# Shorter lag between row products and transposes on the tensor engine, and finer row batches for the layer-norm statistics

A Trainium2 kernel in raw Bass, reviewed for correctness before it was run.

## The reference

~~~python
import numpy as np
import jax
import jax.numpy as jnp
def _softmax(x, axis=-1):
    return jax.nn.softmax(x, axis=axis)
def _gelu(x):
    return jax.nn.gelu(x, approximate=True)
def _silu(x):
    return jax.nn.silu(x)
def _sigmoid(x):
    return jax.nn.sigmoid(x)
def _layernorm(x, axis=-1, eps=1e-05):
    m = jnp.mean(x, axis=axis, keepdims=True)
    v = jnp.var(x, axis=axis, keepdims=True)
    return (x - m) / jnp.sqrt(v + eps)
def _scatter_add(tgt, idx, src, axis=0):
    return tgt.at[idx].add(src)
def _segment_sum(src, seg, n):
    return jax.ops.segment_sum(src, seg, n)
kernel_name = 'mk_vit_tower_d2_tok_img1024_r4_2649e9'
def setup_inputs(seed: int=0):
    np.random.seed(seed)
    _w = jnp.asarray
    def _rec_inputs():
        import jax
        import jax.numpy as jnp
        _rk = jax.random.key(seed)
        x = -0.00016672 + 0.999947 * jax.random.normal(jax.random.fold_in(_rk, 1), (16, 3, 96, 96), jnp.float32)
        return x
    x = _rec_inputs()
    def _L0_tok_setup():
        import jax, jax.numpy as jnp
        import numpy as np
        IMG = 96
        PATCH = 16
        C_IN = 3
        EMBED = 256
        NPH = IMG // PATCH
        NUM_PATCHES = NPH * NPH
        PATCH_DIM = PATCH * PATCH * C_IN
        key = jax.random.key(seed)
        k_x, k_w, k_b, k_cls, k_pos = jax.random.split(key, 5)
        x = jax.random.normal(k_x, (64, C_IN, IMG, IMG), dtype=jnp.float32)
        W = jax.random.normal(k_w, (EMBED, PATCH_DIM), dtype=jnp.float32) * (1.0 / np.sqrt(PATCH_DIM))
        b = jax.random.normal(k_b, (EMBED,), dtype=jnp.float32) * 0.01
        cls_token = jax.random.normal(k_cls, (1, 1, EMBED), dtype=jnp.float32) * 0.02
        pos_embed = jax.random.normal(k_pos, (1, NUM_PATCHES + 1, EMBED), dtype=jnp.float32) * 0.02
        return {'x': x, 'W': W, 'b': b, 'cls_token': cls_token, 'pos_embed': pos_embed}
    _L0_tok_all = _L0_tok_setup()
    _L0_tok_in = {k: v for k, v in _L0_tok_all.items() if k in ('W', 'b', 'cls_token', 'pos_embed')}
    del _L0_tok_all
    def _L0_attn_setup():
        import jax, jax.numpy as jnp
        import numpy as np
        B, T, C = (64, 64, 256)
        N_HEAD, HEAD_SIZE, KV_RANK = (16, 64, 128)
        BLOCK_SIZE = 64
        key = jax.random.key(seed)
        ks = jax.random.split(key, 5)
        HD = N_HEAD * HEAD_SIZE
        def init(k, shape):
            fan_in = shape[0]
            bound = 1.0 / np.sqrt(fan_in)
            return jax.random.uniform(k, shape, jnp.float32, -bound, bound)
        return {'x': jax.random.normal(ks[0], (B, T, C), jnp.float32), 'w_kv_down': init(ks[1], (C, KV_RANK)), 'w_kv_up': init(ks[2], (KV_RANK, 2 * HD)), 'w_q': init(ks[3], (C, HD)), 'w_out': init(ks[4], (HD, C))}
    _L0_attn_all = _L0_attn_setup()
    _L0_attn_in = {k: v for k, v in _L0_attn_all.items() if k in ('w_kv_down', 'w_kv_up', 'w_q', 'w_out')}
    del _L0_attn_all
    def _L0_ffn_setup():
        import jax, jax.numpy as jnp
        import numpy as np
        CAPACITY = 2
        B, S, D, E, I = (4, 1024, 256, 8, 1024)
        key = jax.random.key(seed)
        k0, k1, k2, k3, k4 = jax.random.split(key, 5)
        x = jax.random.normal(k0, (B, S, D), dtype=jnp.float32)
        gate_w = jax.random.normal(k1, (E, D), dtype=jnp.float32) * 0.006
        w_gate = jax.random.normal(k2, (E, I, D), dtype=jnp.float32) * (1.0 / np.sqrt(D))
        w_up = jax.random.normal(k3, (E, I, D), dtype=jnp.float32) * (1.0 / np.sqrt(D))
        w_down = jax.random.normal(k4, (E, D, I), dtype=jnp.float32) * (1.0 / np.sqrt(I))
        return {'x': x, 'gate_w': gate_w, 'w_gate': w_gate, 'w_up': w_up, 'w_down': w_down}
    _L0_ffn_all = _L0_ffn_setup()
    _L0_ffn_in = {k: v for k, v in _L0_ffn_all.items() if k in ('gate_w', 'w_gate', 'w_up', 'w_down')}
    del _L0_ffn_all
    def _L1_attn_setup():
        import jax, jax.numpy as jnp
        import numpy as np
        B, T, D = (1, 512, 256)
        H, DH, DV, DF = (16, 64, 64, 1024)
        EPS_LN = 1e-05
        EPS_DEN = 1e-06
        def _layernorm(x, g, b):
            m = jnp.mean(x, axis=-1, keepdims=True)
            v = jnp.mean((x - m) ** 2, axis=-1, keepdims=True)
            return (x - m) / jnp.sqrt(v + EPS_LN) * g + b
        def _phi(x):
            return jax.nn.elu(x) + 1.0
        def _linear_attention(x, Wq, Wk, Wv, Wo):
            b, t, d = x.shape
            Q = _phi((x @ Wq).reshape(b, t, H, DH)).transpose(0, 2, 1, 3)
            K = _phi((x @ Wk).reshape(b, t, H, DH)).transpose(0, 2, 1, 3)
            V = (x @ Wv).reshape(b, t, H, DV).transpose(0, 2, 1, 3)
            KV = jnp.einsum('bhti,bhtj->bhtij', K, V)
            S = jnp.cumsum(KV, axis=2)
            z = jnp.cumsum(K, axis=2)
            num = jnp.einsum('bhti,bhtij->bhtj', Q, S)
            den = jnp.maximum(jnp.einsum('bhti,bhti->bht', Q, z), EPS_DEN)[..., None]
            out = (num / den).transpose(0, 2, 1, 3).reshape(b, t, H * DV)
            return out @ Wo
        key = jax.random.key(seed)
        ks = jax.random.split(key, 8)
        s = 0.02
        return {'x': jax.random.normal(ks[0], (B, T, D), dtype=jnp.float32), 'ln1_g': jnp.ones((D,), jnp.float32), 'ln1_b': jnp.zeros((D,), jnp.float32), 'Wq': jax.random.normal(ks[1], (D, H * DH), jnp.float32) * s, 'Wk': jax.random.normal(ks[2], (D, H * DH), jnp.float32) * s, 'Wv': jax.random.normal(ks[3], (D, H * DV), jnp.float32) * s, 'Wo': jax.random.normal(ks[4], (H * DV, D), jnp.float32) * s, 'ln2_g': jnp.ones((D,), jnp.float32), 'ln2_b': jnp.zeros((D,), jnp.float32), 'Wf1': jax.random.normal(ks[5], (D, DF), jnp.float32) * s, 'Wf2': jax.random.normal(ks[6], (DF, D), jnp.float32) * s}
    _L1_attn_all = _L1_attn_setup()
    _L1_attn_in = {k: v for k, v in _L1_attn_all.items() if k in ('ln1_g', 'ln1_b', 'Wq', 'Wk', 'Wv', 'Wo', 'ln2_g', 'ln2_b', 'Wf1', 'Wf2')}
    del _L1_attn_all
    def _L1_ffn_setup():
        import jax, jax.numpy as jnp
        import numpy as np
        DIM = 256
        HIDDEN = 512
        N_EXPERTS = 8
        TOP_K = 2
        EPS = 1e-06
        def rms_norm(x, scale, eps=EPS):
            ms = jnp.mean(jnp.square(x.astype(jnp.float32)), axis=-1, keepdims=True)
            s = scale.astype(jnp.float32) * jax.lax.rsqrt(ms + eps)
            return x * s.astype(x.dtype)
        def moe_linear(xf, ids, W):
            E = W.shape[0]
            out = jnp.zeros((xf.shape[0], W.shape[1]), dtype=xf.dtype)
            for e in range(E):
                out = out + jnp.where((ids == e)[:, None], xf @ W[e].T, 0.0)
            return out
        key = jax.random.key(seed)
        k1, k2, k3, k4 = jax.random.split(key, 4)
        x = jax.random.normal(k1, (4, 1024, DIM), dtype=jnp.float32)
        norm_scale = jnp.ones((DIM,), dtype=jnp.float32)
        w_router = jax.random.normal(k2, (N_EXPERTS, DIM), dtype=jnp.float32) / np.sqrt(DIM)
        lim_up = np.sqrt(6.0 / (DIM + 2 * HIDDEN))
        w_up = jax.random.uniform(k3, (N_EXPERTS, 2 * HIDDEN, DIM), dtype=jnp.float32, minval=-lim_up, maxval=lim_up)
        lim_dn = np.sqrt(6.0 / (HIDDEN + DIM))
        w_down = jax.random.uniform(k4, (N_EXPERTS, DIM, HIDDEN), dtype=jnp.float32, minval=-lim_dn, maxval=lim_dn)
        return {'x': x, 'norm_scale': norm_scale, 'w_router': w_router, 'w_up': w_up, 'w_down': w_down}
    _L1_ffn_all = _L1_ffn_setup()
    _L1_ffn_in = {k: v for k, v in _L1_ffn_all.items() if k in ('norm_scale', 'w_router', 'w_up', 'w_down')}
    del _L1_ffn_all
    return {'x': x, 'L0_tok_W': _L0_tok_in['W'], 'L0_tok_b': _L0_tok_in['b'], 'L0_tok_cls_token': _L0_tok_in['cls_token'], 'L0_tok_pos_embed': _L0_tok_in['pos_embed'], 'L0_attn_w_kv_down': _L0_attn_in['w_kv_down'], 'L0_attn_w_kv_up': _L0_attn_in['w_kv_up'], 'L0_attn_w_q': _L0_attn_in['w_q'], 'L0_attn_w_out': _L0_attn_in['w_out'], 'L0_ffn_gate_w': _L0_ffn_in['gate_w'], 'L0_ffn_w_gate': _L0_ffn_in['w_gate'], 'L0_ffn_w_up': _L0_ffn_in['w_up'], 'L0_ffn_w_down': _L0_ffn_in['w_down'], 'L1_attn_ln1_g': _L1_attn_in['ln1_g'], 'L1_attn_ln1_b': _L1_attn_in['ln1_b'], 'L1_attn_Wq': _L1_attn_in['Wq'], 'L1_attn_Wk': _L1_attn_in['Wk'], 'L1_attn_Wv': _L1_attn_in['Wv'], 'L1_attn_Wo': _L1_attn_in['Wo'], 'L1_attn_ln2_g': _L1_attn_in['ln2_g'], 'L1_attn_ln2_b': _L1_attn_in['ln2_b'], 'L1_attn_Wf1': _L1_attn_in['Wf1'], 'L1_attn_Wf2': _L1_attn_in['Wf2'], 'L1_ffn_norm_scale': _L1_ffn_in['norm_scale'], 'L1_ffn_w_router': _L1_ffn_in['w_router'], 'L1_ffn_w_up': _L1_ffn_in['w_up'], 'L1_ffn_w_down': _L1_ffn_in['w_down']}
def reference(x, L0_tok_W, L0_tok_b, L0_tok_cls_token, L0_tok_pos_embed, L0_attn_w_kv_down, L0_attn_w_kv_up, L0_attn_w_q, L0_attn_w_out, L0_ffn_gate_w, L0_ffn_w_gate, L0_ffn_w_up, L0_ffn_w_down, L1_attn_ln1_g, L1_attn_ln1_b, L1_attn_Wq, L1_attn_Wk, L1_attn_Wv, L1_attn_Wo, L1_attn_ln2_g, L1_attn_ln2_b, L1_attn_Wf1, L1_attn_Wf2, L1_ffn_norm_scale, L1_ffn_w_router, L1_ffn_w_up, L1_ffn_w_down):
    import jax
    import jax.numpy as jnp
    def _L0_tok_ref(x, W, b, cls_token, pos_embed):
        import jax, jax.numpy as jnp
        import numpy as np
        IMG = 96
        PATCH = 16
        C_IN = 3
        EMBED = 256
        NPH = IMG // PATCH
        NUM_PATCHES = NPH * NPH
        PATCH_DIM = PATCH * PATCH * C_IN
        B, C, H, Wd = x.shape
        nph, npw = (H // PATCH, Wd // PATCH)
        patches = x.reshape(B, C, nph, PATCH, npw, PATCH)
        patches = patches.transpose(0, 2, 4, 1, 3, 5)
        patches = patches.reshape(B, nph * npw, C * PATCH * PATCH)
        proj = jnp.einsum('bnd,ed->bne', patches, W) + b
        cls = jnp.broadcast_to(cls_token, (B, 1, cls_token.shape[-1]))
        out = jnp.concatenate([cls, proj], axis=1) + pos_embed
        return out
    def _L0_attn_ref(x, w_kv_down, w_kv_up, w_q, w_out):
        import jax, jax.numpy as jnp
        import numpy as np
        B, T, C = (64, 64, 256)
        N_HEAD, HEAD_SIZE, KV_RANK = (16, 64, 128)
        BLOCK_SIZE = 64
        Bx, Tx, Cx = x.shape
        HD = N_HEAD * HEAD_SIZE
        latent_kv = x @ w_kv_down
        kv = latent_kv @ w_kv_up
        k, v = (kv[..., :HD], kv[..., HD:])
        k = k.reshape(Bx, Tx, N_HEAD, HEAD_SIZE)
        v = v.reshape(Bx, Tx, N_HEAD, HEAD_SIZE)
        q = (x @ w_q).reshape(Bx, Tx, N_HEAD, HEAD_SIZE)
        scale = HEAD_SIZE ** (-0.5)
        att = jnp.einsum('bqhd,bkhd->bhqk', q, k) * scale
        causal = jnp.tril(jnp.ones((Tx, Tx), dtype=bool))
        att = jnp.where(causal, att, -jnp.inf)
        att = jax.nn.softmax(att, axis=-1)
        y = jnp.einsum('bhqk,bkhd->bqhd', att, v)
        y = y.reshape(Bx, Tx, HD)
        return y @ w_out
    def _L0_ffn_ref(x, gate_w, w_gate, w_up, w_down):
        import jax, jax.numpy as jnp
        import numpy as np
        CAPACITY = 2
        B, S, D = x.shape
        E = gate_w.shape[0]
        k = S // E * CAPACITY
        logits = jnp.einsum('bsd,ed->bse', x, gate_w)
        affinity = jax.nn.softmax(logits, axis=-1)
        affinity = jnp.transpose(affinity, (0, 2, 1))
        gating, idx = jax.lax.top_k(affinity, k)
        bidx = jnp.arange(B)[:, None, None]
        x_in = x[bidx, idx]
        h = jax.nn.silu(jnp.einsum('bekd,eid->beki', x_in, w_gate)) * jnp.einsum('bekd,eid->beki', x_in, w_up)
        x_e = jnp.einsum('beki,edi->bekd', h, w_down)
        out = jnp.zeros_like(x).at[bidx, idx].add(gating[..., None] * x_e)
        return out
    def _L1_attn_ref(x, ln1_g, ln1_b, Wq, Wk, Wv, Wo, ln2_g, ln2_b, Wf1, Wf2):
        import jax, jax.numpy as jnp
        import numpy as np
        B, T, D = (1, 512, 256)
        H, DH, DV, DF = (16, 64, 64, 1024)
        EPS_LN = 1e-05
        EPS_DEN = 1e-06
        def _layernorm(x, g, b):
            m = jnp.mean(x, axis=-1, keepdims=True)
            v = jnp.mean((x - m) ** 2, axis=-1, keepdims=True)
            return (x - m) / jnp.sqrt(v + EPS_LN) * g + b
        def _phi(x):
            return jax.nn.elu(x) + 1.0
        def _linear_attention(x, Wq, Wk, Wv, Wo):
            b, t, d = x.shape
            Q = _phi((x @ Wq).reshape(b, t, H, DH)).transpose(0, 2, 1, 3)
            K = _phi((x @ Wk).reshape(b, t, H, DH)).transpose(0, 2, 1, 3)
            V = (x @ Wv).reshape(b, t, H, DV).transpose(0, 2, 1, 3)
            KV = jnp.einsum('bhti,bhtj->bhtij', K, V)
            S = jnp.cumsum(KV, axis=2)
            z = jnp.cumsum(K, axis=2)
            num = jnp.einsum('bhti,bhtij->bhtj', Q, S)
            den = jnp.maximum(jnp.einsum('bhti,bhti->bht', Q, z), EPS_DEN)[..., None]
            out = (num / den).transpose(0, 2, 1, 3).reshape(b, t, H * DV)
            return out @ Wo
        x = x + _linear_attention(_layernorm(x, ln1_g, ln1_b), Wq, Wk, Wv, Wo)
        h = _layernorm(x, ln2_g, ln2_b)
        x = x + jax.nn.gelu(h @ Wf1, approximate=False) @ Wf2
        return x
    def _L1_ffn_ref(x, norm_scale, w_router, w_up, w_down):
        import jax, jax.numpy as jnp
        import numpy as np
        DIM = 256
        HIDDEN = 512
        N_EXPERTS = 8
        TOP_K = 2
        EPS = 1e-06
        def rms_norm(x, scale, eps=EPS):
            ms = jnp.mean(jnp.square(x.astype(jnp.float32)), axis=-1, keepdims=True)
            s = scale.astype(jnp.float32) * jax.lax.rsqrt(ms + eps)
            return x * s.astype(x.dtype)
        def moe_linear(xf, ids, W):
            E = W.shape[0]
            out = jnp.zeros((xf.shape[0], W.shape[1]), dtype=xf.dtype)
            for e in range(E):
                out = out + jnp.where((ids == e)[:, None], xf @ W[e].T, 0.0)
            return out
        B, S, D = x.shape
        skip = x
        xn = rms_norm(x, norm_scale)
        scores = (xn @ w_router.T).astype(jnp.float32)
        scores_topk, idx = jax.lax.top_k(scores, TOP_K)
        weights = jax.nn.softmax(scores_topk, axis=-1)
        xf = jnp.broadcast_to(xn[..., None, :], (B, S, TOP_K, D)).reshape(-1, D)
        ids = idx.reshape(-1)
        up = moe_linear(xf, ids, w_up)
        u, gate = jnp.split(up, 2, axis=-1)
        h = u * jax.nn.silu(gate)
        down = moe_linear(h, ids, w_down)
        down = down.reshape(B, S, TOP_K, D)
        out = jnp.sum(down * weights[..., None].astype(down.dtype), axis=-2)
        return out + skip
    h = _L0_tok_ref(x, L0_tok_W, L0_tok_b, L0_tok_cls_token, L0_tok_pos_embed)
    h = h + _L0_attn_ref(_layernorm(h, axis=-1), L0_attn_w_kv_down, L0_attn_w_kv_up, L0_attn_w_q, L0_attn_w_out)
    h = h + _L0_ffn_ref(_layernorm(h, axis=-1), L0_ffn_gate_w, L0_ffn_w_gate, L0_ffn_w_up, L0_ffn_w_down)
    h = h + _L1_attn_ref(_layernorm(h, axis=-1), L1_attn_ln1_g, L1_attn_ln1_b, L1_attn_Wq, L1_attn_Wk, L1_attn_Wv, L1_attn_Wo, L1_attn_ln2_g, L1_attn_ln2_b, L1_attn_Wf1, L1_attn_Wf2)
    h = h + _L1_ffn_ref(_layernorm(h, axis=-1), L1_ffn_norm_scale, L1_ffn_w_router, L1_ffn_w_up, L1_ffn_w_down)
    return h
_drawn_inputs = setup_inputs
def setup_inputs(seed=0):
    import zlib
    import numpy as np
    out = dict(_drawn_inputs(seed))
    spreads = {'L1_attn_ln1_g': (1.0, 0.6),
     'L1_attn_ln1_b': (0.0, 0.698),
     'L1_attn_ln2_g': (1.0, 0.6),
     'L1_attn_ln2_b': (0.0, 0.8),
     'L1_ffn_norm_scale': (1.0, 0.2)}
    factors = {'L0_tok_b': 2.84, 'L0_attn_w_q': 2.692, 'L1_attn_Wq': 8.0, 'L1_attn_Wk': 8.0}
    for name, (base, spread) in spreads.items():
        noise = np.random.default_rng([zlib.crc32(name.encode()), seed]).standard_normal(out[name].shape)
        drawn = base * np.exp(spread * noise) if base else spread * noise
        out[name] = jnp.asarray(drawn.astype(out[name].dtype))
    for name, factor in factors.items():
        out[name] = (out[name] * factor).astype(out[name].dtype)
    return out
~~~

## The kernel before

This version passed the check below.

Parts that the change does not touch are left out, as marked.

~~~python
from contextlib import ExitStack
import concourse.bass as bass
from concourse import mybir
ALU = mybir.AluOpType
ACT = mybir.ActivationFunctionType
AXX = mybir.AxisListType.X
F32 = mybir.dt.float32
F32R = mybir.dt.float32r
BF16 = mybir.dt.bfloat16
U32 = mybir.dt.uint32
P = 128
IMAGES, D, SEQ = 16, 256, 37
TOK = IMAGES * SEQ
KD = D // P
NG, TG = IMAGES // 2, 2 * SEQ
GROUPS = [(TG * g, TG) for g in range(NG)]
TILES = [(t, min(P, TOK - t)) for t in range(0, TOK, P)]
NT = len(TILES)
EARLY = 2 * P
MEETS = [(t0 // TG, (t0 + size - 1) // TG) for t0, size in TILES]
PARTS = [sum(b - a + 1 for a, b in MEETS[:i]) for i in range(NT + 1)]
HALF = TOK // 2
PD = 768
KP = PD // P
HEADS, DH = 16, 64
HD = HEADS * DH
KH = HD // P
RANK = 128
HU = 8
UNITS = NG * HEADS // HU
LAG = 3
NPM = LAG + 1
EXPERTS = 8
GE = NG * EXPERTS
PICKS = SEQ // EXPERTS * 2
# ... lines 36 to 39 left out
DF = 1024
KF = DF // P
BLOCKS = (2 * TOK + EXPERTS * (P - 1)) // P
LEVELS = -(-TOK // P)
EPS_LN, EPS_RMS, EPS_DEN = 1e-5, 1e-6, 1e-6
SCALE = DH ** -0.5
MASKED = -1e30
W0 = 2 * KD * I0 + K0 * D
W1 = KD * 2 * I1 + K1 * D
BANK = 512
CONST = {}
_at = 0
for _name, _width in [("ident", P), ("addmask", TG), ("mulmask", TG), ("same_group", NG),
                      ("same_expert", EXPERTS), ("token_of_row", NT), ("image_start", 2),
                      ("tokens", TOK), ("experts", EXPERTS), ("filled", LEVELS),
                      ("before", P)]:
    CONST[_name] = (_at, _at + _width)
    _at += _width
NCONST = _at
GAIN1, BIAS1, GAIN2, BIAS2, NSCALE = range(5)
VALUE_PIECES = [sum(PARTS[f + 1] - PARTS[f] for f in range(i % 2, i + 1, 2)) for i in range(NT)]
def tiles_of(g):
    return [i for i in range(NT) if MEETS[i][0] <= g <= MEETS[i][1]]
def batches(tiles):
    return [range(i, min(i + 2, len(tiles))) for i in range(0, len(tiles), 2)]
FFN_BATCHES = [range(0, 2)] + [range(i, i + 1) for i in range(2, NT)]
def column_pieces(t0, n):
    out = []
    if t0 < BANK:
        w = min(n, BANK - t0)
        out.append((lambda m: m, lambda m: t0, 0, w))
    if t0 + n > BANK:
        a = max(t0, BANK)
        out.append((lambda m: 2, lambda m: a - BANK + m * (TOK - BANK), a - t0, t0 + n - a))
    return out
def vit_tower(nc, patches_a, patches_b, tok_w, places, add_a, add_b, w_q, w_kvd, w_kvu, w_out, gate_w, w_e0,
              l1_wq, l1_wk, l1_wv, l1_wo, l1_wf1, l1_wf2, params, router, w_e1, consts, out):
    with ExitStack() as ctx:
        base = (nc.sbuf_base + 31) // 32 * 32
        end = nc.sbuf_usable_end
        def put(name, shape, offset, dt=F32):
# ... lines 81 to 84 left out
        def sem(name):
            return ctx.enter_context(nc.semaphore(name))
# ... lines 87 to 94 left out
        par, at = put("par", [P, KD, 5], at)
        gw, at = put("gw", [P, KD, EXPERTS], at)
        rw, at = put("rw", [P, KD, EXPERTS], at)
        stat = []
        for n in range(6):
            s_, at = put(f"stat{n}", [P, 8, 12], at)
            stat.append(s_)
        att_small, at = put("att_small", [P, 2, NPM, 3, HU], at)
        rsm, at = put("rsm", [P, 4, 8 * 8], at)
# ... lines 104 to 125 left out
        B = at
# ... lines 127 to 167 left out
        C = at
# ... lines 169 to 183 left out
        E = at
# ... lines 185 to 224 left out
        ps = ctx.enter_context(nc.psum_tensor("ps", [P, 8, BANK], F32))
        def const(name, rows=P):
            a, z_ = CONST[name]
            return cst[0:rows, a:z_]
# ... lines 229 to 237 left out
        class Rows:
            def __init__(self, name, two=False):
                self.made, self.added = sem(name + "_made"), sem(name + "_added")
                self.var, self.rstd = sem(name + "_var"), sem(name + "_rstd")
# ... lines 242 to 284 left out
        xs = nc.dram_tensor("xs", ((BLOCKS + 2) * P, D), F32, kind="Internal").ap()
        block = ctx.enter_context(nc.Block())
        @block.sync
        def _(sp):
# ... lines 289 to 315 left out
            sp.dma_start(wout[:], w_out).then_inc(d_par, 16)
            sp.dma_start(gw[:], gate_w).then_inc(d_par, 16)
            sp.dma_start(rw[:], router).then_inc(d_par, 16)
            sp.dma_start(par[:], params).then_inc(d_par, 16)
            sp.wait_ge(zeros_set, 1)
            sp.dma_start(xs.rearrange("(n p) d -> p n d", p=P), zeros[:]).then_inc(d_zeroed, 16)
            sp.wait_ge(r_tok.made, NT)
            sp.dma_start(slot0[1][:], w_e0[1]).then_inc(d_e0[1], 16)
            sp.wait_ge(d_zeroed, 16)
            place_values(a0)
            sp.dma_start(slot0[0][:], w_e0[0]).then_inc(d_e0[0], 16)
            sp.wait_ge(r_out0.made, NT)
            sp.dma_start(slot0[2][:], w_e0[2]).then_inc(d_e0[2], 16)
            for e in range(3, EXPERTS):
# ... lines 330 to 337 left out
            for n in range(2):
                sp.dma_start(slot1[n][:], w_e1[n]).then_inc(d_e1[n], 16)
            sp.wait_ge(r_ffn.made, NT)
            for n in range(2, 4):
                sp.dma_start(slot1[n][:], w_e1[n]).then_inc(d_e1[n], 16)
# ... lines 343 to 354 left out
        MID_BANKS = [0, 1, 2, 3, 6]
        GATHER_BANKS = [[7, 6], [4, 5]]
# ... lines 357 to 371 left out
        WF_CHUNKS = sum(len(chunks(w)) for w, _, _ in parts_f)
# ... lines 373 to 400 left out
        def _(pe):
            def rows(r, tiles, product, src, step_lag=4, first=0, scores=None, ring=range(4)):
                n = len(tiles)
                for s in range(n + step_lag):
                    if first <= s < n:
                        if s >= len(ring):
                            pe.wait_ge(r.added, s - len(ring) + 1)
                        product(s, ps[0:tiles[s][1], ring[s % len(ring)], 0:D]).then_inc(r.made, 1)
                    if s >= step_lag:
                        i = s - step_lag
                        pe.wait_ge(r.normed, i + 1)
                        if i >= 2:
                            pe.wait_ge(r.xt, i - 1)
                        turn(src[0:tiles[i][1], i, :], tiles[i][1], 4 + i % 2).then_inc(r.turned, 1)
                        if scores is not None and i >= 1:
                            pe.wait_ge(r.xt, i)
                            scores(i - 1)
                if scores is not None:
                    pe.wait_ge(r.xt, n)
                    scores(n - 1)
            def router_scores(xt, weights, spans, made):
                def scores(i):
                    for n, (t0, size) in enumerate(spans):
                        if sum(TILES[i]) - TILES[i][1] < t0 + size <= sum(TILES[i]):
# ... lines 425 to 446 left out
            def job_bank(j, lhs, rhs):
                return ps[0:lhs.shape[1], j % 8, 0:rhs.shape[1]]
            def attention(a, values, out_rows, tiles, product):
                for s in range(UNITS + LAG + 1):
                    if s < 2 * NT:
# ... lines 452 to 495 left out
                    if i >= 0:
                        pe.wait_ge(a.masked, UNITS - 1 + i // 2 if i < 2 else UNITS)
                        pe.wait_ge(a.y, units_before(sum(tiles[i])))
                        product(i, ps[0:tiles[i][1], i, 0:D]).then_inc(out_rows.made, 1)
            def units_before(token):
                return -(-token // TG) * (HEADS // HU)
            def product_of(lhs, rhs, blocks, tiles):
                def product(s, dst):
                    t0, size = tiles[s]
                    for k in range(blocks):
                        last = nc.tensor.matmul(dst, lhs[:, k, t0:t0 + size], rhs[:, k, :],
                                                start=(k == 0), stop=(k == blocks - 1))
                    return last
                return product
            pe.wait_ge(d_tok, 32)
            def patch_rows(i, dst):
                t0, size = TILES[i]
                if t0 == EARLY:
                    pe.wait_ge(d_pat[1], 16)
                if i == NT - 1:
                    pe.wait_ge(d_const, 16)
                src, t = (pat_a, t0) if t0 < EARLY else (pat_b, t0 - EARLY)
                for k in range(KP):
                    if i == 0 and k == KP // 2:
                        pe.wait_ge(d_pat[0], 32)
                    nc.tensor.matmul(dst, src[:, k, t:t + size], wtok[:, k, :], start=(k == 0), stop=False)
                if i == 0:
                    pe.wait_ge(addp_set, 1)
                return nc.tensor.matmul(dst, place_of[:, t0:t0 + size], addp[:, 0, :], start=False, stop=True)
            rows(r_tok, TILES, patch_rows, x)
            projections(a0, jobs0, {0: [(w0_split, len(chunks(wkvd)) + len(chunks(wq0))), (r_tok.xt, 3)],
                                    1: [(r_tok.xt, NT)],
                                    2 + KH: [(a0.by_act, 1), (a0.by_dve, 1), (w0_split_up, len(chunks(wkvu)))]})
            pe.wait_ge(a0.by_act, (len(jobs0) + 1) // 2)
            pe.wait_ge(a0.by_dve, len(jobs0) // 2)
            pe.wait_ge(d_par, 64)
            product = product_of(qt, wout, KH, TILES)
            attention(a0, values0, r_out0, TILES, product)
            pe.wait_ge(a0.y, UNITS)
            rows(r_out0, TILES, product, x, first=LAG + 1, scores=router_scores(xt_a, gw, GROUPS, logits0))
            fresh = [True] * 3
            def residual(tiles):
                for i in tiles:
                    t0, size = TILES[i]
                    for m in range(KD):
                        for bank, col, off, w in column_pieces(t0, size):
                            bk = bank(m)
                            nc.tensor.matmul(ps[:, bk, col(m):col(m) + w], h[0:size, i, m * P:(m + 1) * P],
                                             ident[0:size, off:off + w], start=fresh[bk], stop=False,
                                             skip_group_check=True)
                            fresh[bk] = False
            residual(range(0, 2))
            pe.wait_ge(affinity_set, 1)
            nc.tensor.transpose(ps[0:GE, 7, 0:TG], rsm[0:TG, 2, :], ident[0:TG, 0:TG]).then_inc(affinity_made, 1)
            residual(range(2, 4))
            pe.wait_ge(d_ready, 1)
            for n in range(2):
                nc.tensor.matmul(ps[:, 4 + n, :], ones_r[0:GE, :], d_idx[0:GE, n * BANK:(n + 1) * BANK],
                                 start=True, stop=True)
            for n in range(2):
                last = nc.tensor.matmul(ps[:, 6, n * EXPERTS:(n + 1) * EXPERTS], d_pick[0:GE, n, :],
                                        const("same_expert", GE), start=True, stop=True)
            last.then_inc(picks_made, 1)
            residual(range(4, NT))
            pe.wait_ge(xg_split, NT)
            for c in range(2):
                for k in range(KD):
                    fresh_bank = True
                    for i, (_, size) in enumerate(TILES):
                        first, last_g = max(MEETS[i][0], c * NG // 2), min(MEETS[i][1], (c + 1) * NG // 2 - 1)
                        if first > last_g:
                            continue
                        pe.wait_ge(onehot_set, NT if c else i + 1)
# ... lines 569 to 627 left out
            def h2_rows(s, dst):
                if s == 0:
                    pe.wait_ge(h2t_set, 3)
                t0, size = TILES[s]
                for k in range(KD):
                    last = nc.tensor.transpose(dst[:, k * P:(k + 1) * P], xt_a[:, k, t0:t0 + size], ident)
                return last
            rows(r_mid, TILES, h2_rows, nrm, ring=MID_BANKS)
            projections(a1, jobs1, {0: [(w_split, 2 * KD), (x_split, 3), (h2_set, NT)],
                                    4: [(r_mid.xt, NT)],
                                    KH: [(w_split, 4 * KD)],
                                    len(jobs1) // 2: [(x_split, NT)]})
            pe.wait_ge(w_split, 6 * KD)
            pe.wait_ge(a1.by_act, (len(jobs1) + 1) // 2)
            pe.wait_ge(a1.by_dve, len(jobs1) // 2)
            product = product_of(qt, wo1, KH, TILES)
            attention(a1, values1, r_out1, TILES, product)
            pe.wait_ge(a1.y, UNITS)
            rows(r_out1, TILES, product, nrm, first=LAG + 1)
            pe.wait_ge(r_out1.xt, NT)
            pe.wait_ge(wf_split, WF_CHUNKS)
            for j in range(2 * KF):
                c, m = j // KF, j % KF
                if j % KF == 0:
                    pe.wait_ge(x_split, NT + (NT if c else 3))
                if j >= 8:
                    pe.wait_ge(ffn_act, j - 7)
                operands = in_parts((wf1_hi, wf1_lo), (xb_hi, xb_lo), KD, slice(m * P, (m + 1) * P), half(c))
                for k, (lhs, rhs) in enumerate(operands):
                    last = nc.tensor.matmul(ps[:, j % 8, 0:HALF], lhs, rhs, start=(k == 0),
                                            stop=(k == len(operands) - 1))
                last.then_inc(ffn_made, 1)
            def ffn_rows(i, dst):
                t0, size = TILES[i]
                pe.wait_ge(ffn_act, 2 * KF if i == NT - 1 else KF + 1 + i)
                pe.wait_ge(ft_split, KF if t0 + size <= HALF else 2 * KF)
                pairs = [(fp[:, k, t0:t0 + size], wp[:, 0, k * D:(k + 1) * D]) for k in range(KF)
                         for fp, wp in ((ft_hi, wf2_hi), (ft_lo, wf2_hi), (ft_hi, wf2_lo))]
                for k, (lhs, rhs) in enumerate(pairs):
                    last = nc.tensor.matmul(dst, lhs, rhs, start=(k == 0), stop=(k == len(pairs) - 1))
                return last
            rows(r_ffn, TILES, ffn_rows, xn1, scores=router_scores(xt_b, rw, TILES, logits1))
            pe.wait_ge(chosen_set, 1)
            for f in range(NT):
                nc.tensor.matmul(ps[:, 4, (f + 1) * EXPERTS:(NT + 1) * EXPERTS].rearrange("p (i e) -> p i e", e=EXPERTS),
                                 ones_bf[:], chosen[:, f * EXPERTS:(f + 1) * EXPERTS].unsqueeze(1)
                                 .broadcast_to([P, NT - f, EXPERTS]), start=(f == 0), stop=False,
                                 skip_group_check=True)
            nc.tensor.matmul(ps[:, 4, 0:NT * EXPERTS], before_bf[:], chosen[:], start=False, stop=True,
                             skip_group_check=True).then_inc(ranked, 1)
            def turn_block(landed):
                pe.wait_ge(d_xblk, landed)
# ... lines 680 to 707 left out
        def _(act):
            def turned(r, dst, gain=None, bias=None, tiles=range(NT)):
                for i in tiles:
                    t0, size = TILES[i]
# ... lines 712 to 715 left out
                    for k in range(KD if gain is not None else 0):
# ... lines 717 to 719 left out
                        else:
                            last = nc.scalar.activation(dst[:, k, t0:t0 + size], src[:, k, :], ACT.Identity,
                                                        scale=par[:, k, gain:gain + 1],
                                                        bias=par[:, k, bias:bias + 1])
                    last.then_inc(r.xt, 1)
            def attention(a, softmax):
                for s in range(UNITS + LAG + 1):
# ... lines 727 to 765 left out
            for i, (t0, size) in enumerate(TILES):
                act.wait_ge(r_tok.turned, i + 1)
                nc.scalar.activation(xa_hi[:, :, t0:t0 + size], turned_tile(i, size), ACT.Copy).then_inc(x0_high, 1)
            for j in range(2):
# ... lines 770 to 779 left out
            for i, (_, size) in enumerate(TILES):
                act.wait_ge(r_out0.normed, i + 1)
                nc.scalar.activation(x_hi[0:size, i, :], x[0:size, i, :], ACT.Copy).then_inc(xg_high, 1)
            act.wait_ge(shifted0, 1)
# ... lines 784 to 804 left out
            act.wait_ge(comb0, EXPERTS)
            nc.scalar.activation(xt_a[:, 0, 0:BANK], ps[:, 0, :], ACT.Copy).then_inc(h2t_set, 1)
            nc.scalar.activation(xt_a[:, :, BANK:TOK],
                                 ps[:, 2, 0:2 * (TOK - BANK)].rearrange("p (m n) -> p m n", m=2),
                                 ACT.Copy).then_inc(h2t_set, 1)
            act.wait_ge(d_par, 64)
            for i, (_, size) in enumerate(TILES):
                act.wait_ge(r_mid.made, i + 1)
                nc.scalar.activation(h2[0:size, i, :], ps[0:size, MID_BANKS[i], 0:D], ACT.Copy).then_inc(h2_set, 1)
            turned(r_mid, xt_b, GAIN1, BIAS1)
            for j in range(len(jobs1)):
                act.wait_ge(a1.made, j + 1)
                if j >= 4:
                    act.wait_ge((a1.by_act, a1.by_dve)[j % 2], (j - 4) // 2 + 1)
                nc.scalar.activation(phi[:, j % 4, 0, :], job_result(j, jobs1[j][1]), ACT.Relu,
                                     scale=-1.0).then_inc(a1.relu, 1)
                act.wait_ge(a1.relu, j + 1)
                nc.scalar.activation(phi[:, j % 4, 1, :], phi[:, j % 4, 0, :], ACT.Exp,
                                     scale=-1.0).then_inc(a1.expd, 1)
            attention(a1, False)
            turned(r_out1, xt_b, GAIN2, BIAS2)
            for j in range(2 * KF):
                c, m = j // KF, j % KF
                act.wait_ge(ffn_made, j + 1)
                nc.scalar.activation(ft[:, m, c * HALF:(c + 1) * HALF], ps[:, j % 8, 0:HALF],
                                     ACT.Gelu).then_inc(ffn_act, 1)
            for n, tiles in enumerate(FFN_BATCHES):
                act.wait_ge(r_ffn.rstd2, n + 1)
                for i in tiles:
                    size = TILES[i][1]
                    nc.scalar.activation(xn1[0:size, i, :], w_rows[0:size, i, :], ACT.Copy,
                                         scale=stat[0][0:size, i, 9:10]).then_inc(r_ffn.normed, 1)
                turned(r_ffn, xt_b, NSCALE, tiles=tiles)
            act.wait_ge(diff1, 1)
            nc.scalar.activation(picks[:, 3, 0:NT], picks[:, 2, 0:NT], ACT.Exp).then_inc(exped1, 1)
            def load_block(row):
                src = xs[bass.ds(row, P), :] if not isinstance(row, int) else xs[row:row + P, :]
                act.dma_start(xblk[:], src).then_inc(d_xblk, 16)
            def scaled_block():
                for k in range(KD):
                    last = nc.scalar.activation(xbt[:, k, :], ps[:, 2, k * P:(k + 1) * P], ACT.Copy,
                                                scale=par[:, k, NSCALE:NSCALE + 1])
# ... lines 847 to 867 left out
        def _(dve):
# ... lines 869 to 873 left out
            def split_x(r):
                for i, (t0, size) in enumerate(TILES):
                    dve.wait_ge(r.xt, i + 1)
                    link(nc.vector.tensor_copy(xb_hi[:, :, t0:t0 + size], xt_b[:, :, t0:t0 + size]))
                    nc.vector.tensor_tensor(xb_lo[:, :, t0:t0 + size], xt_b[:, :, t0:t0 + size],
                                            xb_hi[:, :, t0:t0 + size].bitcast(F32), ALU.subtract).then_inc(x_split, 1)
            def moments(src, tiles, batch, s_, rms=False):
                for i in batch:
                    size = tiles[i][1]
                    last = nc.vector.bn_stats(s_[0:size, i, 0:6], src[0:size, i, :])
                link(last)
                for i in batch:
                    size = tiles[i][1]
                    last = nc.vector.bn_aggr(s_[0:size, i, 6:8], s_[0:size, i, 0:6])
                link(last)
                col = [s_[:, batch[0]:batch[-1] + 1, n] for n in range(12)]
                if rms:
                    link(nc.vector.tensor_tensor(col[10], col[6], col[6], ALU.mult))
                    return nc.vector.scalar_tensor_tensor(col[8], col[7], EPS_RMS, col[10], ALU.add, ALU.add)
                return nc.vector.tensor_scalar(col[8], col[7], EPS_LN, None, ALU.add)
            def normalise(dst, src, tiles, i, s_):
                size = tiles[i][1]
                return nc.vector.tensor_scalar(dst[0:size, i, :], src[0:size, i, :], s_[0:size, i, 6:7],
                                               s_[0:size, i, 9:10], ALU.subtract, ALU.mult)
            def rows(r, tiles, dst, addend, normed, s_, meanwhile=None):
                parts = batches(tiles)
                for s in range(len(parts) + 1):
                    if s < len(parts):
                        for i in parts[s]:
                            size = tiles[i][1]
                            if meanwhile is not None and i == len(tiles) - 2:
                                meanwhile()
                            dve.wait_ge(r.made, i + 1)
                            if addend is None:
                                last = nc.vector.tensor_copy(dst[0:size, i, :], ps[0:size, i % 4, 0:D])
                            else:
                                last = nc.vector.tensor_tensor(dst[0:size, i, :], ps[0:size, i % 4, 0:D],
                                                               addend(i, size), ALU.add)
                            last.then_inc(r.added, 1)
                        dve.wait_ge(r.added, parts[s][-1] + 1)
                        moments(dst, tiles, parts[s], s_).then_inc(r.var, 1)
                    if s >= 1:
                        dve.wait_ge(r.rstd, s)
                        for i in parts[s - 1]:
                            normalise(normed, dst, tiles, i, s_).then_inc(r.normed, 1)
            def attention(a, softmax):
                mask = const("addmask" if softmax else "mulmask", TG)
# ... lines 921 to 957 left out
            nc.vector.memset(zeros[:], 0.0).then_inc(zeros_set, 1)
            dve.wait_ge(stats_set, len(stat) + 1)
            dve.wait_ge(d_add, 48)
            nc.vector.tensor_tensor(addp[:, 0, :], addp[:, 0, :], addp[:, 1, :], ALU.add).then_inc(addp_set, 1)
# ... lines 962 to 970 left out
            for i, (t0, size) in enumerate(TILES):
                dve.wait_ge(x0_high, i + 1)
                nc.vector.tensor_tensor(xa_lo[:, :, t0:t0 + size], turned_tile(i, size),
                                        xa_hi[:, :, t0:t0 + size].bitcast(F32), ALU.subtract).then_inc(r_tok.xt, 1)
            for j in range(2):
                dve.wait_ge(lat_high, j + 1)
# ... lines 977 to 987 left out
            rows(r_out0, TILES, h, lambda s, n: h[0:n, s, :], x, stat[1])
            dve.wait_ge(logits0, NG)
            lg = ps[0:TG, 6, 0:GE].rearrange("p (g e) -> p g e", g=NG)
            r3 = [rsm[0:TG, n, :].rearrange("p (g e) -> p g e", g=NG) for n in range(4)]
# ... lines 992 to 1060 left out
            dve.wait_ge(comb0, EXPERTS)
            nc.vector.tensor_copy(xt_a[:, 1, 0:BANK], ps[:, 1, :]).then_inc(h2t_set, 1)
            parts = batches(TILES)
            for s in range(len(parts) + 2):
                if s < len(parts):
                    dve.wait_ge(h2_set, parts[s][-1] + 1)
                    moments(h2, TILES, parts[s], stat[2]).then_inc(r_mid.var, 1)
                if 1 <= s <= len(parts):
                    dve.wait_ge(r_mid.rstd, s)
                    for i in parts[s - 1]:
                        last = normalise(z, h2, TILES, i, stat[2])
                    link(last)
                    moments(z, TILES, parts[s - 1], stat[3]).then_inc(r_mid.var2, 1)
                if s >= 2:
                    dve.wait_ge(r_mid.rstd2, s - 1)
                    for i in parts[s - 2]:
                        normalise(nrm, z, TILES, i, stat[3]).then_inc(r_mid.normed, 1)
            split_x(r_mid)
            for j, (_, dst) in enumerate(jobs1):
                done = (a1.by_act, a1.by_dve)[j % 2]
                dve.wait_ge(a1.expd, j + 1)
                nc.vector.scalar_tensor_tensor(dst, job_result(j, dst), 1.0, phi[:, j % 4, 1, :],
                                               ALU.add, ALU.max).then_inc(done, 1)
            attention(a1, False)
            rows(r_out1, TILES, z, lambda s, n: z[0:n, s, :], nrm, stat[4])
            split_x(r_out1)
            for i, (_, size) in enumerate(TILES):
                last = nc.vector.tensor_tensor(h2[0:size, i, :], z[0:size, i, :], h2[0:size, i, :], ALU.add)
            link(last)
            for j in range(2 * KF):
                cols, m = half(j // KF), j % KF
                dve.wait_ge(ffn_act, j + 1)
                link(nc.vector.tensor_copy(ft_hi[:, m, cols], ft[:, m, cols]))
                nc.vector.tensor_tensor(ft_lo[:, m, cols], ft[:, m, cols], ft_hi[:, m, cols].bitcast(F32),
                                        ALU.subtract).then_inc(ft_split, 1)
            for s in range(len(FFN_BATCHES) + 1):
                if s < len(FFN_BATCHES):
                    for i in FFN_BATCHES[s]:
                        size = TILES[i][1]
                        dve.wait_ge(r_ffn.made, i + 1)
                        nc.vector.tensor_tensor(h2[0:size, i, :], ps[0:size, i % 4, 0:D], h2[0:size, i, :],
                                                ALU.add).then_inc(r_ffn.added, 1)
                    dve.wait_ge(r_ffn.added, FFN_BATCHES[s][-1] + 1)
                    moments(h2, TILES, FFN_BATCHES[s], stat[5]).then_inc(r_ffn.var, 1)
                if s >= 1:
                    dve.wait_ge(r_ffn.rstd, s)
                    for i in FFN_BATCHES[s - 1]:
                        last = normalise(w_rows, h2, TILES, i, stat[5])
                    link(last)
                    moments(w_rows, TILES, FFN_BATCHES[s - 1], stat[0], rms=True).then_inc(r_ffn.var2, 1)
            sc = g_rows[:, 1, :]
            link(nc.vector.memset(sc, 0.0))
            dve.wait_ge(logits1, NT)
            last_size = TILES[-1][1]
            nc.vector.tensor_copy(sc[:, 0:(NT - 1) * 8], ps[:, 6, 0:(NT - 1) * 8])
            link(nc.vector.tensor_copy(sc[0:last_size, (NT - 1) * 8:NT * 8], ps[0:last_size, 6, (NT - 1) * 8:NT * 8]))
            tops = picks[:, 0, :].rearrange("p (i n) -> p i n", i=NT)
            sc3 = sc.rearrange("p (i n) -> p i n", i=NT)
            for i in range(NT):
                last = nc.vector.max(tops[:, i, :], sc3[:, i, :])
            link(last)
            for i in range(NT):
                last = nc.vector.max_index(idx_u[:, i, :], tops[:, i, :], sc3[:, i, :])
            link(last)
            idf1 = picks[:, 1, :].rearrange("p (i n) -> p i n", i=NT)
# ... lines 1126 to 1168 left out
            link(nc.vector.tensor_tensor(weight_b, weight_a, picks[:, 3, 0:NT], ALU.mult))
            for n, (of_a, of_b) in enumerate(((a_low, b_low), (b_low, a_low))):
                nc.vector.tensor_tensor(picks[:, 3, n * NT:(n + 1) * NT], weight_a, of_a, ALU.mult)
                link(nc.vector.tensor_tensor(picks[:, 0, n * NT:(n + 1) * NT], weight_b, of_b, ALU.mult))
            nc.vector.tensor_tensor(picks[:, 5, 0:2 * NT], picks[:, 3, 0:2 * NT], picks[:, 0, 0:2 * NT], ALU.add)
            for i, (_, size) in enumerate(TILES):
                last = nc.vector.tensor_tensor(s_sum[0:size, i, :], w_rows[0:size, i, :], h2[0:size, i, :], ALU.add)
            link(last)
            dve.sem_inc(y_set, 1)
# ... lines 1178 to 1187 left out
            dve.wait_ge(d_low, 16 * NT)
            for i, (_, size) in enumerate(TILES):
                last = nc.vector.scalar_tensor_tensor(
                    s_sum[0:size, i, :], picked[0:size, 0, i, :], picks[0:size, 5, i:i + 1],
                    s_sum[0:size, i, :], ALU.mult, ALU.add)
            link(last)
            for i, (_, size) in enumerate(TILES):
                dve.wait_ge(d_high[i], 16)
                nc.vector.scalar_tensor_tensor(
                    orow[0:size, i, :], picked[0:size, 1, i, :], picks[0:size, 5, NT + i:NT + i + 1],
                    s_sum[0:size, i, :], ALU.mult, ALU.add).then_inc(out_set, 1)
        @block.gpsimd
        def _(pool):
            for s_ in stat:
                nc.gpsimd.memset(s_[:], 1.0).then_inc(stats_set, 1)
            nc.gpsimd.memset(neg_half[:], -0.5).then_inc(stats_set, 1)
            pool.wait_ge(stats_set, len(stat) + 1)
            def roots(var, rstd, s_):
                for n, b in enumerate(batches(TILES)):
                    root(n, b, var, rstd, s_)
            def root(n, b, var, rstd, s_):
                pool.wait_ge(var, n + 1)
                nc.gpsimd.tensor_tensor(s_[:, b[0]:b[-1] + 1, 9], s_[:, b[0]:b[-1] + 1, 8],
                                        neg_half[:].broadcast_to([P, len(b)]), ALU.pow).then_inc(rstd, 1)
            def attention(a, softmax):
                shape = [TG, HU, TG]
                for s in range(UNITS + 2):
                    if not softmax and s % 2 == 0 and s >= 2:
                        (w, hi, lo), k, cols = wf_chunks[s // 2 - 1]
                        pool.wait_ge(w_high, 6 * KD + s // 2)
                        nc.gpsimd.tensor_tensor(lo[:, k, cols], w[:, k, cols], hi[:, k, cols].bitcast(F32),
                                                ALU.subtract).then_inc(wf_split, 1)
                    if s >= 2:
                        b = (s - 2) % NPM
# ... lines 1222 to 1230 left out
            def low_parts(part, before, made, done):
                w, hi, lo = part
                for n, (k, cols) in enumerate(chunks(w)):
                    pool.wait_ge(made, before + n + 1)
                    nc.gpsimd.tensor_tensor(lo[:, k, cols], w[:, k, cols], hi[:, k, cols].bitcast(F32),
                                            ALU.subtract).then_inc(done, 1)
            roots(r_tok.var, r_tok.rstd, stat[0])
            low_parts(parts0[2], len(chunks(wkvd)) + len(chunks(wq0)), w0_high, w0_split_up)
            attention(a0, True)
            roots(r_out0.var, r_out0.rstd, stat[1])
            pool.wait_ge(r_out0.turned, NT)
            for i, (_, size) in enumerate(TILES):
                pool.wait_ge(xg_high, i + 1)
                nc.gpsimd.tensor_tensor(x_lo[0:size, i, :], x[0:size, i, :], x_hi[0:size, i, :].bitcast(F32),
                                        ALU.subtract).then_inc(xg_split, 1)
            def two(r, parts, s_a, s_b):
                for s in range(len(parts) + 1):
                    if s < len(parts):
                        root(s, parts[s], r.var, r.rstd, s_a)
                    if s >= 1:
                        root(s - 1, parts[s - 1], r.var2, r.rstd2, s_b)
            low_parts(parts1[0], 0, w_high, w_split)
            low_parts(parts1[1], 2 * KD, w_high, w_split)
            two(r_mid, batches(TILES), stat[2], stat[3])
            low_parts(parts1[2], 4 * KD, w_high, w_split)
            attention(a1, False)
            roots(r_out1.var, r_out1.rstd, stat[4])
            two(r_ffn, FFN_BATCHES, stat[5], stat[0])
            pool.wait_ge(d_zeroed, 16)
            pool.wait_ge(pos_set, 1)
            for n in range(2):
                for i, (_, size) in enumerate(TILES):
                    nc.gpsimd.indirect_dma_start(
                        out=xs, out_offset=bass.IndirectOffsetOnAxis(ap=pos[0:size, n, i:i + 1], axis=0),
                        in_=xn1[0:size, i, :], in_offset=None).then_inc(d_sorted[n], 16)
            pool.sem_inc(d_y, 16)
            for n, done in enumerate((d_low, None)):
                pool.wait_ge(stored, n + 1)
                for i, (_, size) in enumerate(TILES):
                    nc.gpsimd.indirect_dma_start(
                        out=picked[0:size, n, i, :], out_offset=None, in_=xs,
                        in_offset=bass.IndirectOffsetOnAxis(ap=pos[0:size, n, i:i + 1], axis=0))\
                        .then_inc(done or d_high[i], 16)
# ... lines 1274 to 1294 left out
def kernel(**inputs):
# ... lines 1296 to 1313 left out
    E = EXPERTS
# ... lines 1315 to 1336 left out
    args = [nc.dram_tensor(k, v.shape, _mybir.dt.from_np(v.dtype), kind="ExternalInput").ap()
            for k, v in arrays.items()]
    args.append(nc.dram_tensor("out_rows", (TOK, D), F32, kind="ExternalOutput").ap())
# ... lines 1340 to 1343 left out
~~~

## The change

The change shortens the wait between a token tile's product and its normalised transpose. The vector and GPSIMD engines take the layer-norm rows as one batch of two tiles followed by single tiles (`STREAM`) in every `rows` call, as the FFN rows already did. The tensor engine then starts turning tiles earlier, with `step_lag` 3 for the patch embedding and 2 for both attention outputs. The wait for the last transposes of `r_out1` moves to the first FFN product that reuses their banks, so four products can start sooner.

~~~diff
--- before.py
+++ after.py
@@ -61,9 +61,9 @@
 def tiles_of(g):
     return [i for i in range(NT) if MEETS[i][0] <= g <= MEETS[i][1]]
 def batches(tiles):
     return [range(i, min(i + 2, len(tiles))) for i in range(0, len(tiles), 2)]
-FFN_BATCHES = [range(0, 2)] + [range(i, i + 1) for i in range(2, NT)]
+STREAM = [range(0, 2)] + [range(i, i + 1) for i in range(2, NT)]
 def column_pieces(t0, n):
     out = []
     if t0 < BANK:
         w = min(n, BANK - t0)
@@ -521,9 +521,9 @@
                     nc.tensor.matmul(dst, src[:, k, t:t + size], wtok[:, k, :], start=(k == 0), stop=False)
                 if i == 0:
                     pe.wait_ge(addp_set, 1)
                 return nc.tensor.matmul(dst, place_of[:, t0:t0 + size], addp[:, 0, :], start=False, stop=True)
-            rows(r_tok, TILES, patch_rows, x)
+            rows(r_tok, TILES, patch_rows, x, step_lag=3)
             projections(a0, jobs0, {0: [(w0_split, len(chunks(wkvd)) + len(chunks(wq0))), (r_tok.xt, 3)],
                                     1: [(r_tok.xt, NT)],
                                     2 + KH: [(a0.by_act, 1), (a0.by_dve, 1), (w0_split_up, len(chunks(wkvu)))]})
             pe.wait_ge(a0.by_act, (len(jobs0) + 1) // 2)
@@ -531,9 +531,9 @@
             pe.wait_ge(d_par, 64)
             product = product_of(qt, wout, KH, TILES)
             attention(a0, values0, r_out0, TILES, product)
             pe.wait_ge(a0.y, UNITS)
-            rows(r_out0, TILES, product, x, first=LAG + 1, scores=router_scores(xt_a, gw, GROUPS, logits0))
+            rows(r_out0, TILES, product, x, step_lag=2, first=LAG + 1, scores=router_scores(xt_a, gw, GROUPS, logits0))
             fresh = [True] * 3
             def residual(tiles):
                 for i in tiles:
                     t0, size = TILES[i]
@@ -642,15 +642,16 @@
             pe.wait_ge(a1.by_dve, len(jobs1) // 2)
             product = product_of(qt, wo1, KH, TILES)
             attention(a1, values1, r_out1, TILES, product)
             pe.wait_ge(a1.y, UNITS)
-            rows(r_out1, TILES, product, nrm, first=LAG + 1)
-            pe.wait_ge(r_out1.xt, NT)
+            rows(r_out1, TILES, product, nrm, step_lag=2, first=LAG + 1)
             pe.wait_ge(wf_split, WF_CHUNKS)
             for j in range(2 * KF):
                 c, m = j // KF, j % KF
                 if j % KF == 0:
                     pe.wait_ge(x_split, NT + (NT if c else 3))
+                if j == 4:
+                    pe.wait_ge(r_out1.xt, NT)
                 if j >= 8:
                     pe.wait_ge(ffn_act, j - 7)
                 operands = in_parts((wf1_hi, wf1_lo), (xb_hi, xb_lo), KD, slice(m * P, (m + 1) * P), half(c))
                 for k, (lhs, rhs) in enumerate(operands):
@@ -827,9 +828,9 @@
                 c, m = j // KF, j % KF
                 act.wait_ge(ffn_made, j + 1)
                 nc.scalar.activation(ft[:, m, c * HALF:(c + 1) * HALF], ps[:, j % 8, 0:HALF],
                                      ACT.Gelu).then_inc(ffn_act, 1)
-            for n, tiles in enumerate(FFN_BATCHES):
+            for n, tiles in enumerate(STREAM):
                 act.wait_ge(r_ffn.rstd2, n + 1)
                 for i in tiles:
                     size = TILES[i][1]
                     nc.scalar.activation(xn1[0:size, i, :], w_rows[0:size, i, :], ACT.Copy,
@@ -895,9 +896,9 @@
                 size = tiles[i][1]
                 return nc.vector.tensor_scalar(dst[0:size, i, :], src[0:size, i, :], s_[0:size, i, 6:7],
                                                s_[0:size, i, 9:10], ALU.subtract, ALU.mult)
             def rows(r, tiles, dst, addend, normed, s_, meanwhile=None):
-                parts = batches(tiles)
+                parts = STREAM
                 for s in range(len(parts) + 1):
                     if s < len(parts):
                         for i in parts[s]:
                             size = tiles[i][1]
@@ -1092,23 +1093,23 @@
                 dve.wait_ge(ffn_act, j + 1)
                 link(nc.vector.tensor_copy(ft_hi[:, m, cols], ft[:, m, cols]))
                 nc.vector.tensor_tensor(ft_lo[:, m, cols], ft[:, m, cols], ft_hi[:, m, cols].bitcast(F32),
                                         ALU.subtract).then_inc(ft_split, 1)
-            for s in range(len(FFN_BATCHES) + 1):
-                if s < len(FFN_BATCHES):
-                    for i in FFN_BATCHES[s]:
+            for s in range(len(STREAM) + 1):
+                if s < len(STREAM):
+                    for i in STREAM[s]:
                         size = TILES[i][1]
                         dve.wait_ge(r_ffn.made, i + 1)
                         nc.vector.tensor_tensor(h2[0:size, i, :], ps[0:size, i % 4, 0:D], h2[0:size, i, :],
                                                 ALU.add).then_inc(r_ffn.added, 1)
-                    dve.wait_ge(r_ffn.added, FFN_BATCHES[s][-1] + 1)
-                    moments(h2, TILES, FFN_BATCHES[s], stat[5]).then_inc(r_ffn.var, 1)
+                    dve.wait_ge(r_ffn.added, STREAM[s][-1] + 1)
+                    moments(h2, TILES, STREAM[s], stat[5]).then_inc(r_ffn.var, 1)
                 if s >= 1:
                     dve.wait_ge(r_ffn.rstd, s)
-                    for i in FFN_BATCHES[s - 1]:
+                    for i in STREAM[s - 1]:
                         last = normalise(w_rows, h2, TILES, i, stat[5])
                     link(last)
-                    moments(w_rows, TILES, FFN_BATCHES[s - 1], stat[0], rms=True).then_inc(r_ffn.var2, 1)
+                    moments(w_rows, TILES, STREAM[s - 1], stat[0], rms=True).then_inc(r_ffn.var2, 1)
             sc = g_rows[:, 1, :]
             link(nc.vector.memset(sc, 0.0))
             dve.wait_ge(logits1, NT)
             last_size = TILES[-1][1]
@@ -1202,9 +1203,9 @@
                 nc.gpsimd.memset(s_[:], 1.0).then_inc(stats_set, 1)
             nc.gpsimd.memset(neg_half[:], -0.5).then_inc(stats_set, 1)
             pool.wait_ge(stats_set, len(stat) + 1)
             def roots(var, rstd, s_):
-                for n, b in enumerate(batches(TILES)):
+                for n, b in enumerate(STREAM):
                     root(n, b, var, rstd, s_)
             def root(n, b, var, rstd, s_):
                 pool.wait_ge(var, n + 1)
                 nc.gpsimd.tensor_tensor(s_[:, b[0]:b[-1] + 1, 9], s_[:, b[0]:b[-1] + 1, 8],
@@ -1254,9 +1255,9 @@
             two(r_mid, batches(TILES), stat[2], stat[3])
             low_parts(parts1[2], 4 * KD, w_high, w_split)
             attention(a1, False)
             roots(r_out1.var, r_out1.rstd, stat[4])
-            two(r_ffn, FFN_BATCHES, stat[5], stat[0])
+            two(r_ffn, STREAM, stat[5], stat[0])
             pool.wait_ge(d_zeroed, 16)
             pool.wait_ge(pos_set, 1)
             for n in range(2):
                 for i, (_, size) in enumerate(TILES):
~~~

## The check

The check is the build for the chip, then a run in the instruction-level simulator with its race detector on. The run must end, and the outputs must be finite and agree with the reference within bounds. The ways it can end:

A. it passes
B. a data race: two accesses to the same memory (SBUF, PSUM or DRAM) that nothing orders, a PSUM bank conflict among them
C. a semaphore race: a wait that different increments can meet, or an increment or clear that is not ordered with a wait and can change what the wait sees
D. deadlock or hang: instructions wait on each other for ever, whether the build finds the cycle, the simulator stops, or the run times out
E. NaN or inf turns up in an output or on the way
F. wrong values: finite, but they differ from the reference by more than the check allows
G. a read of memory that was never written or still holds another tile's data, or an access out of bounds
H. the build refuses the kernel: no space, an operand or instruction that the hardware rules do not allow, or a check of the builder such as low-precision accumulation
I. the chip stops the program with an error

## The review, before the run

With TOK = 592 there are NT = 5 tiles of 128, 128, 128, 128 and 80 rows. `STREAM` is [0,1], [2], [3], [4], so four batches replace three.

**Batch counts.** Vector `rows` now increments `r.var` four times and waits `r.rstd` up to 4. Pool `roots` enumerates the same `STREAM` and increments `rstd` four times. `r_mid` still uses `batches(TILES)` on both sides, and `r_ffn` only has a renamed list. These counts match.

**Progress, r_tok, step_lag=3.** The tensor engine makes products 0 to 3, then at s=3 waits `normed >= 1`. The vector engine reaches that after tile 2 (`made >= 3`) and `rstd >= 1`. Product 4 waits `added >= 1`. Turn 2 at s=5 waits `xt >= 1`, which needs the vector engine's whole `rows` call and so `made >= 5`; product 4 was issued at s=4. There is no cycle. `meanwhile` now runs after tiles 0 and 1 are normalised, which removes a dependency.

**Progress, r_out0 and r_out1, step_lag=2.** Tiles 0 to 3 come from `attention` (`first=LAG + 1`), so `made >= 4` on entry. Turns 0 and 1 need `made >= 3`. Product 4 is issued at s=4, before turn 2. Turn 3 needs `normed >= 4`, hence `made >= 5`, which is met.

**PSUM.** Turns use banks 4 and 5, and tile i >= 2 waits `r.xt, i - 1`. Product 4 reuses bank 0 after `added >= 1`. Scores use bank 6 after `pe.wait_ge(a.y, UNITS)`.

**Moved wait.** FFN products j=0..3 use banks 0 to 3. Their vector reads precede the `x_split` increments that j=0 waits for. Products 4 and 5 take banks 4 and 5 after `r_out1.xt >= 5`. At j=0 the count `NT + 3` covers columns 0 to 383, and `half(0)` needs 296. This is safe.

**Statistics slots.** Pool writes column 9 of one tile's slot while the vector engine writes other tiles' slots, as in the FFN rows before. This is safe.

**Constants: least trusted.** A transpose needs the identity, which is a column range of `cst` (`CONST["ident"]`). The tensor engine's visible wait for that load is in `patch_rows`: `if i == NT - 1: pe.wait_ge(d_const, 16)`. It runs when product 4 is issued, at s=4.

With the old lag of 4, turn 0 also fell at s=4, after product 4 in the same trip. The wait therefore covered every transpose.

With `step_lag=3`, trip s=3 issues product 3, waits `r_tok.normed >= 1` and calls `turn` for tile 0. The wait on `d_const` comes one trip later. Turn 0 thus reads `ident` with no wait on its DMA.

No visible chain supplies the order:
- The tensor engine has waited `d_tok`, `d_pat[0]`, `d_pat[1]` and `addp_set`.
- `addp_set` rests on `stats_set` and `d_add`.
- `normed` rests on `made`, `added` and `rstd`.
- Pool's `rstd` rests on `stats_set` and `var`.

None of these is `d_const`. A load finishing on `d_pat[1]` proves nothing about the `cst` load here: the Trainium skill's DMA page says that DMAs on one queue or engine are not ordered and that the completion semaphore is the ordering available.

Only hidden code could close this, such as a wait inside `turn`, or one in the vector lines before `rows(r_tok, ...)`. The existing placement at exactly NT - 1 = 4, the old lag, suggests that neither exists.

The race detector should report the DMA write of `cst` against the transpose's read. If the load is late in simulated time, the read could instead meet bytes that were never written. The later transposes and the `r_out0`/`r_out1` calls are covered, because the wait has run by then.

**Numerics.** Arithmetic per row is unchanged; only the grouping differs.

Chances: A 0.13, B 0.73, C 0.01, D 0.03, E 0.03, F 0.01, G 0.05, H 0.01, I 0.00

Forecast: B

## The result

The version failed with a data race.

~~~text
RaceCondition: Single-core race (core 0)
READ(cst_49) without proper synchronization with prior op WRITE(cst_49) that updates d_const to 16, but this READ only waited on d_const >= 0. The prior op is SDMA packets on HWDGE queue of SP (qSPDynamicHW) engines 0,1,2,3,4,5,6,7,8,9,10,11,12,13,14,15 (#8 on engine 0).
Prior Instruction I-169 :  SP DMACopy out=[dt.float32@cst_49_set:[[1032, 128], [1, 1032]]] in=[dt.float32@consts_set:[[1032, 128], [1, 1032]]] queue=qSPDynamicHW mode=Copy oob_is_err=True cce_op=AluOpType.bypass single_packet=False ant_dge_precooked=True  update:S[d_const]+=16
Current Instruction I-516 :  PE Matmult wait:S[tok_normed]>=1 out=[dt.float32@ps_set+2048:[[4096, 128], [1, 128]]] in=[dt.float32@cst_49_set:[[1032, 128], [1, 128]], dt.float32@x_71_set:[[1280, 128], [1, 128]]] start_tensor_calc=True stop_tensor_calc=True is_transpose=True tile_size=(128, 128) tile_position=(0, 0) 
~~~

## The repair

A later version passed the same check. Against the failing version:

~~~diff
--- before.py
+++ after.py
@@ -506,19 +506,19 @@
                         last = nc.tensor.matmul(dst, lhs[:, k, t0:t0 + size], rhs[:, k, :],
                                                 start=(k == 0), stop=(k == blocks - 1))
                     return last
                 return product
             pe.wait_ge(d_tok, 32)
             def patch_rows(i, dst):
                 t0, size = TILES[i]
                 if t0 == EARLY:
                     pe.wait_ge(d_pat[1], 16)
-                if i == NT - 1:
+                if i == NT - 2:
                     pe.wait_ge(d_const, 16)
                 src, t = (pat_a, t0) if t0 < EARLY else (pat_b, t0 - EARLY)
                 for k in range(KP):
                     if i == 0 and k == KP // 2:
                         pe.wait_ge(d_pat[0], 32)
                     nc.tensor.matmul(dst, src[:, k, t:t + size], wtok[:, k, :], start=(k == 0), stop=False)
                 if i == 0:
                     pe.wait_ge(addp_set, 1)
                 return nc.tensor.matmul(dst, place_of[:, t0:t0 + size], addp[:, 0, :], start=False, stop=True)
~~~

## Why

**The fault.** Two lines of the tensor engine's program no longer fit together. The only visible wait there on the constants' load sits inside the patch product, `if i == NT - 1: pe.wait_ge(d_const, 16)`. The changed call is `rows(r_tok, TILES, patch_rows, x, step_lag=3)`.

The transposes need the identity, a column range of `cst`. Nothing at `turn` is shown to wait for it. The wait protects them only by its place in the instruction order.

**Counting the trips.** TOK is 16 × 37 = 592, so there are NT = 5 tiles and the wait is issued with product 4, at s = 4. `rows` issues `product(s, ...)` first in a trip, then turns tile `i = s - step_lag`.

- With the old default `step_lag=4`, trip s = 4 issues product 4, and so the wait, and then turns tile 0. The first transpose follows the wait in the same trip.
- With `step_lag=3`, trip s = 3 issues product 3, waits `r_tok.normed >= 1` and turns tile 0. The wait on `d_const` comes one trip later.

**The message.** The reader, I-516, is a PE transpose that waits `tok_normed>=1`. Its output is `ps_set+2048`, and 2048 / 512 is bank 4, which is `4 + i % 2` for i = 0. It reads the first 128 columns of `cst_49` and the start of `x_71`, so it is the turn of tile 0.

The writer, I-169, is the SP DMA that fills `cst_49` and adds 16 to `d_const`. The detector says the read "only waited on d_const >= 0": no wait on PE, direct or through another engine's semaphore, had ordered it after that load.

**The repair.** One line changes: `if i == NT - 2:`. NT - 2 is 3, so the wait is issued with product 3 at s = 3, ahead of the turn of tile 0 in the same trip. Every later transpose follows it in PE's order.

This cures the fault. The read now comes after the full completion count of the DMA that writes the bytes, and `step_lag=3` is kept. The cost is that product 3, which does not visibly need the constants, may stall for the load.

**What has nothing to do with it.** The repair leaves these as they were, and the repaired version passed:

- `step_lag=2` in the `r_out0` and `r_out1` calls
- `STREAM` in the GPSIMD row loops
- the `r_out1.xt` wait moved to `j == 4`

Turn 1 of `r_tok` falls at s = 4, after the wait in that trip, so it was covered even in the failing version.

**Not settled.** The old vector order would run a `meanwhile` passed to `rows` before tiles 0 and 1 were normalised, but neither the `r_tok` call nor such a body is shown. Whether it also ordered anything against the load cannot be told. The passing repair shows that the PE wait is enough for this check. The run stopped at this race, so it does not show what values the read would have given.

## On a chip

It could do harm on a chip: with no wait on the completion semaphore, the transpose may read `cst` before the identity has landed, and then the transposed copy of tile 0 that feeds the first attention could be wrong with no error. This rests on the code and on the Trainium skill's DMA page, "DMA: Bandwidth & Descriptors", by which the full completion count is the sign that data has landed. No run shown tells whether the load would in fact be late at that point.

## The review in hindsight

The forecast of B was right, and the cause named was the one the tool reported: the same load, the same reader and the same missing semaphore.

The deciding step was to put the wait and the first transpose on the same trip count: "trip s=3 issues product 3, waits `r_tok.normed >= 1` and calls `turn` for tile 0. The wait on `d_const` comes one trip later." The review then listed what PE had already waited for and found `d_const` behind none of it. It also saw that the old lag put the wait and turn 0 in the same trip, which explains why the earlier version passed.

It kept open that a hidden wait inside `turn` or in the vector lines might close the gap. The run shows that none did.

One small flaw: it says that `meanwhile` moving after the normalisation "removes a dependency". The vector engine's `rows(r_tok, ...)` call and the body of `meanwhile` are not shown, so that is an assumption. It did not affect the verdict.

## What to carry to other kernels

When a change shortens the lag of a software pipeline, look for waits that sit in one stage but protect another, and count again in which trip each is issued. A wait tied to an index such as `NT - 1` may hold only for the old lag. List every operand of the stage that moved earlier, constants such as a transpose's identity included, and name the completion wait on that engine that now precedes it.
